# A change to a kernel

A Trainium2 kernel in raw Bass. Each change is traced through the code before it is run; then its result is given, and at the end why.

## The inputs

The reference program's inputs, by name, type and shape:

~~~text
x: float32 [16, 128, 128]
ctx_1024: float32 [16, 77, 128]
L0_ffn_gate_w: float32 [16, 128]
L0_ffn_w_gate: float32 [16, 128, 64]
L0_ffn_w_up: float32 [16, 128, 64]
L0_ffn_w_down: float32 [16, 64, 128]
L0_ffn_ws_gate: float32 [128, 64]
L0_ffn_ws_up: float32 [128, 64]
L0_ffn_ws_down: float32 [64, 128]
~~~

## The kernel

This version passes the check below.

~~~python
from contextlib import ExitStack
import concourse.bass as bass
from concourse import mybir
def xattn_moe_kernel(nc, x, ctx_kv, ctx_t, gate_t, w_gate, w_up, w_down, ws_gu, ws_down, eye, eye16, spread01, out):
    f32 = mybir.dt.float32
    f32r = mybir.dt.float32r
    bf16 = mybir.dt.bfloat16
    ALU = mybir.AluOpType
    ACT = mybir.ActivationFunctionType
    S, B, H = x.shape
    C = ctx_kv.shape[0]
    E, M = gate_t.shape[1], ws_down.shape[0]
    GB = 4
    NG = B // GB
    T = GB * S
    PAIRS = E // 2
    SLOTS = PAIRS + 1
    LAG = 3
    ABUF = 4
    EPS = 1e-5
    TOPK_EPS = 1e-20
    ROUTE_SCALE = 2.5
    TOP = 2
    ABSENT = -3.0
    RPARTS = 3
    BN6, BN2 = 6, 2
    MAX8 = 8
    es = ExitStack()
    with es:
        def sb(name, shape, dt):
            return es.enter_context(nc.sbuf_tensor(name, shape, dt))
        def psum(name):
            return es.enter_context(nc.psum_tensor(name, [128, 512], f32))
        def sem(name):
            return es.enter_context(nc.semaphore(name))
        xs = sb("xs", [S, B, H], f32)
        cs = sb("cs", [C, B, H], f32)
        xn1 = sb("xn1", [S, B, H], f32)
        xn1T = sb("xn1T", [H, 2, GB, S], f32)
        csT = sb("csT", [H, B, C], f32)
        gel = sb("gel", [C, 2, GB, S], f32)
        xn2 = sb("xn2", [S, GB, H], f32)
        xn2T = sb("xn2T", [H, T], f32)
        xH = sb("xH", [H, B * S], f32r)
        xL = sb("xL", [H, B * S], f32r)
        wraw = sb("wraw", [H, 3, E * M], f32)
        wH = sb("wH", [H, 3, E * M], f32r)
        wL = sb("wL", [H, 3, E * M], f32r)
        shraw = sb("shraw", [H, 2 * M], f32)
        shH = sb("shH", [H, 2 * M], f32r)
        shL = sb("shL", [H, 2 * M], f32r)
        shd = sb("shd", [128, H], f32)
        gwT = sb("gwT", [H, E], f32)
        silu_s = sb("silu_s", [128, 2, T], f32)
        gated = sb("gated", [128, 2, T], f32)
        act = sb("act", [128, ABUF, T], f32)
        actH = sb("actH", [128, ABUF, T], f32r)
        actL = sb("actL", [128, ABUF, T], f32r)
        sh_silu = sb("sh_silu", [128, T], f32)
        sh_act = sb("sh_act", [128, T], f32)
        yT = sb("yT", [H, T], f32)
        st1 = sb("st1", [S, B, BN6], f32)
        mv1 = sb("mv1", [S, B, BN2], f32)
        rs1 = sb("rs1", [S, B], f32)
        ve1 = sb("ve1", [S, B], f32)
        nb1 = sb("nb1", [S, B], f32)
        st2 = sb("st2", [S, GB, BN6], f32)
        mv2 = sb("mv2", [S, GB, BN2], f32)
        rs2 = sb("rs2", [S, GB], f32)
        ve2 = sb("ve2", [S, GB], f32)
        epsc = sb("epsc", [S, GB], f32)
        mhalf = sb("mhalf", [S, B], f32)
        SC = E + MAX8 - TOP
        score = sb("score", [S, GB, SC], f32)
        top8 = sb("top8", [S, GB, MAX8], f32)
        top2 = sb("top2", [S, GB, MAX8], f32)
        picked = sb("picked", [S, GB, SC], f32)
        rsum = sb("rsum", [S, GB], f32)
        rinv = sb("rinv", [S, GB], f32)
        r1 = sb("r1", [S, GB, E], f32)
        r2 = sb("r2", [S, GB, E], f32)
        r3 = sb("r3", [S, GB, E], f32)
        rparts = sb("rparts", [S, GB, 128], bf16)
        routeT = sb("routeT", [RPARTS * E, T], bf16)
        spread = sb("spread", [RPARTS * E, PAIRS, 2, M], bf16)
        warm = sb("warm", [S, 2], f32)
        identf = sb("identf", [128, 128], f32)
        identb = sb("identb", [128, 128], bf16)
        pG = [psum("pG0"), psum("pG1")]
        pU = [psum("pU0"), psum("pU1")]
        pR = [psum("pR0"), psum("pR1")]
        pY = psum("pY")
        pA = psum("pA")
        ld_x = [sem(f"ld_x{g}") for g in range(NG)]
        ld_c0 = sem("ld_c0")
        ld_c = sem("ld_c")
        ld_ct0 = sem("ld_ct0")
        ld_ct = sem("ld_ct")
        ld_gw = sem("ld_gw")
        ld_eye = sem("ld_eye")
        ld_eye16 = sem("ld_eye16")
        ld_spread = sem("ld_spread")
        ld_sh = sem("ld_sh")
        ld_shd = sem("ld_shd")
        ld_w = [sem(f"ld_w{i}") for i in range(3)]
        pool_seq = sem("pool_seq")
        dve_seq = sem("dve_seq")
        score_pad = sem("score_pad")
        warm_in = sem("warm_in")
        mv1_ok = sem("mv1_ok")
        rs1_ok = sem("rs1_ok")
        xn1_ok = sem("xn1_ok")
        xn1_ps = sem("xn1_ps")
        xn1T_ok = sem("xn1T_ok")
        h_ps = sem("h_ps")
        gel_ok = sem("gel_ok")
        att_ps = sem("att_ps")
        x1_ok = sem("x1_ok")
        whi_ok = sem("whi_ok")
        wlo_ok = sem("wlo_ok")
        mv2_ok = sem("mv2_ok")
        rs2_ok = sem("rs2_ok")
        xn2_ok = sem("xn2_ok")
        xn2_ps = sem("xn2_ps")
        xn2T_ok = sem("xn2T_ok")
        xH_ok = sem("xH_ok")
        xL_ok = sem("xL_ok")
        lg_ps = sem("lg_ps")
        score_ok = sem("score_ok")
        rp_ok = sem("rp_ok")
        rt_ps = sem("rt_ps")
        rt_ok = sem("rt_ok")
        gate_ps = sem("gate_ps")
        up_ps = sem("up_ps")
        r_ps = sem("r_ps")
        silu_ok = sem("silu_ok")
        gated_ok = sem("gated_ok")
        act_ok = sem("act_ok")
        actH_ok = sem("actH_ok")
        actL_ok = sem("actL_ok")
        y_ps = sem("y_ps")
        yT_ok = sem("yT_ok")
        yt_ps = sem("yt_ps")
        y_ok = sem("y_ok")
        st_out = sem("st_out")
        xn1T_v = [xn1T[:, i] for i in range(2)]
        gel_v = [gel[:, i] for i in range(2)]
        def bcast(ap2, n):
            return ap2.unsqueeze(2).to_broadcast([S, GB, n])
        block = es.enter_context(nc.Block())
        @block.sync
        def _(sp):
            def load_x(b0, b1, done):
                sp.dma_start(xs[:, b0:b1, :], x[:, b0:b1, :]).then_inc(done, 16)
            load_x(0, GB, ld_x[0])
            load_x(GB, 2 * GB, ld_x[1])
            sp.dma_start(csT[:, 0:GB, :], ctx_t[:, 0:GB, :]).then_inc(ld_ct0, 16)
            load_x(2 * GB, 3 * GB, ld_x[2])
            sp.dma_start(cs[:, 0:GB, :], ctx_kv[:, 0:GB, :]).then_inc(ld_c0, 16)
            load_x(3 * GB, B, ld_x[3])
            sp.dma_start(csT[:, GB:B, :], ctx_t[:, GB:B, :]).then_inc(ld_ct, 16)
            sp.dma_start(cs[:, GB:B, :], ctx_kv[:, GB:B, :]).then_inc(ld_c, 16)
            sp.dma_start(wraw[:, 1], w_up).then_inc(ld_w[1], 16)
            sp.dma_start(shd[M:2 * M, :], ws_down).then_inc(ld_shd, 16)
            sp.dma_start(wraw[:, 2], w_down).then_inc(ld_w[2], 16)
            def store(g):
                sp.wait_ge(y_ok, g + 1)
                sp.dma_start(out[:, bass.ds(g * GB, GB), :], xs[:, bass.ds(g * GB, GB), :]).then_inc(st_out, 16)
            with sp.Fori(0, NG) as g:
                store(g)
            sp.wait_ge(st_out, 16 * NG)
        @block.gpsimd
        def _(pool):
            seq = [0]
            def chain(ins):
                seq[0] += 1
                ins.then_inc(pool_seq, 1)
                pool.wait_ge(pool_seq, seq[0])
            pool.memset(epsc[:, :], EPS)
            chain(pool.memset(mhalf[:, :], -0.5))
            def rstd(var, ve, rs, n, ready, at, done):
                pool.wait_ge(ready, at)
                chain(pool.tensor_scalar(ve, var, EPS, None, op0=ALU.add))
                pool.tensor_tensor(rs, ve, mhalf[:, 0:n], ALU.pow).then_inc(done, 1)
            for g in range(NG):
                b0, b1 = g * GB, (g + 1) * GB
                rstd(mv1[:, b0:b1, 1], ve1[:, b0:b1], rs1[:, b0:b1], GB, mv1_ok, g + 1, rs1_ok)
            def w_lo(lo, raw, hi, n):
                pool.wait_ge(whi_ok, n)
                pool.tensor_tensor(lo, raw, hi.bitcast(f32), ALU.subtract).then_inc(wlo_ok, 1)
            def x_lo(g):
                pool.wait_ge(xH_ok, g + 1)
                pool.tensor_tensor(xL[:, bass.ds(g * T, T)], xn2T[:, :], xH[:, bass.ds(g * T, T)].bitcast(f32),
                                   ALU.subtract).then_inc(xL_ok, 1)
            def ln2_rstd(g):
                rstd(mv2[:, :, 1], ve2[:, :], rs2[:, :], GB, mv2_ok, g + 1, rs2_ok)
            def act_lo(g, k):
                i = (k - 1) % ABUF
                pool.wait_ge(actH_ok, g * PAIRS + k)
                pool.tensor_tensor(actL[:, i], act[:, i], actH[:, i].bitcast(f32), ALU.subtract).then_inc(actL_ok, 1)
            w_lo(shL[:, :], shraw[:, :], shH[:, :], 1)
            w_lo(wL[:, 0], wraw[:, 0], wH[:, 0], 2)
            ln2_rstd(0)
            w_lo(wL[:, 1], wraw[:, 1], wH[:, 1], 3)
            w_lo(wL[:, 2], wraw[:, 2], wH[:, 2], 4)
            act_lo(0, 1)
            def slots(g, nxt):
                for k in range(3, SLOTS):
                    act_lo(g, k - 1)
                    if nxt and k == 3:
                        pool_ln2(g + 1)
                    if nxt and k == 6:
                        x_lo(g + 1)
                if nxt:
                    act_lo(g, SLOTS - 1)
                    act_lo(g + 1, 1)
            seq_at = seq[0]
            def pool_ln2(g):
                pool.wait_ge(mv2_ok, g + 1)
                pool.tensor_tensor(ve2[:, :], mv2[:, :, 1], epsc[:, :], ALU.add).then_inc(pool_seq, 1)
                pool.wait_ge(pool_seq, g + seq_at)
                pool.tensor_tensor(rs2[:, :], ve2[:, :], mhalf[:, 0:GB], ALU.pow).then_inc(rs2_ok, 1)
            with pool.Fori(0, NG - 1) as g:
                slots(g, True)
            slots(NG - 1, False)
        @block.scalar
        def _(a):
            a.dma_start(identf[:, :], eye).then_inc(ld_eye, 16)
            a.dma_start(shraw[:, :], ws_gu).then_inc(ld_sh, 16)
            a.dma_start(wraw[:, 0], w_gate).then_inc(ld_w[0], 16)
            a.dma_start(gwT[:, :], gate_t).then_inc(ld_gw, 16)
            a.dma_start(identb[:, :], eye16).then_inc(ld_eye16, 16)
            a.dma_start(spread[:, :, :, :], spread01).then_inc(ld_spread, 16)
            a.wait_ge(warm_in, 1)
            a.activation(warm[:, 1:2], warm[:, 0:1], ACT.Gelu_apprx_tanh)
            def evac(g):
                a.wait_ge(xn1_ps, g + 1)
                a.copy(xn1T_v[g % 2], pG[g % 2][:, :].rearrange("h (b s) -> h b s", s=S)).then_inc(xn1T_ok, 1)
            def gelu(g):
                a.wait_ge(h_ps, g + 1)
                a.activation(gel_v[g % 2], pU[g % 2][0:C, :].rearrange("c (b s) -> c b s", s=S),
                             ACT.Gelu_apprx_tanh).then_inc(gel_ok, 1)
            def w_hi(hi, raw, loaded):
                a.wait_ge(loaded, 16)
                a.copy(hi, raw).then_inc(whi_ok, 1)
            def x_hi(g):
                a.wait_ge(xn2T_ok, g + 1)
                a.copy(xH[:, bass.ds(g * T, T)], xn2T[:, :]).then_inc(xH_ok, 1)
            def sigmoid(g):
                a.wait_ge(lg_ps, g + 1)
                a.activation(score[:, :, 0:E], pA[:, 0:GB * E].rearrange("s (b e) -> s b e", e=E),
                             ACT.Sigmoid).then_inc(score_ok, 1)
            def silu(g, k):
                a.wait_ge(gate_ps, g * SLOTS + k + 1)
                if k == 0:
                    a.activation(sh_silu[M:2 * M, :], pU[0][0:M, :], ACT.Silu).then_inc(silu_ok, 1)
                else:
                    i = (k - 1) % 2
                    a.activation(silu_s[:, i], pG[i][:, :], ACT.Silu).then_inc(silu_ok, 1)
            def act_hi(g, k):
                i = (k - 1) % ABUF
                a.wait_ge(act_ok, g * PAIRS + k)
                a.copy(actH[:, i], act[:, i]).then_inc(actH_ok, 1)
            def y_copy(g):
                a.wait_ge(y_ps, g + 1)
                a.copy(yT[:, :], pY[:, :]).then_inc(yT_ok, 1)
            evac(0)
            w_hi(shH[:, :], shraw[:, :], ld_sh)
            gelu(0)
            evac(1)
            w_hi(wH[:, 0], wraw[:, 0], ld_w[0])
            gelu(1)
            evac(2)
            w_hi(wH[:, 1], wraw[:, 1], ld_w[1])
            gelu(2)
            evac(3)
            w_hi(wH[:, 2], wraw[:, 2], ld_w[2])
            gelu(3)
            x_hi(0)
            sigmoid(0)
            silu(0, 0)
            silu(0, 1)
            silu(0, 2)
            act_hi(0, 1)
            def slots(g, nxt):
                for k in range(3, SLOTS):
                    silu(g, k)
                    act_hi(g, k - 1)
                    if nxt and k == 6:
                        x_hi(g + 1)
                        sigmoid(g + 1)
                if nxt:
                    silu(g + 1, 0)
                    act_hi(g, SLOTS - 1)
                    silu(g + 1, 1)
                    y_copy(g)
                    silu(g + 1, 2)
                    act_hi(g + 1, 1)
                else:
                    y_copy(g)
            with a.Fori(0, NG - 1) as g:
                slots(g, True)
            slots(NG - 1, False)
        @block.vector
        def _(v):
            seq = [0]
            def chain(ins, base=None):
                seq[0] += 1
                ins.then_inc(dve_seq, 1)
                v.wait_ge(dve_seq, seq[0] if base is None else base + seq[0])
            v.memset(warm[:, 0:1], 0.0).then_inc(warm_in, 1)
            v.memset(rparts[:, :, :], 0.0)
            v.memset(score[:, :, E:SC], ABSENT)
            v.memset(top2[:, :, TOP:MAX8], ABSENT).then_inc(score_pad, 1)
            def ln_apply(dst, src, mv, rs):
                return v.tensor_scalar(dst, src, mv, rs, op0=ALU.subtract, op1=ALU.mult)
            def ln1_stats(b0, b1):
                for b in range(b0, b1):
                    if b % GB == 0:
                        v.wait_ge(ld_x[b // GB], 16)
                    last = v.bn_stats(st1[:, b, :], xs[:, b, :])
                chain(last)
                for b in range(b0, b1):
                    last = v.bn_aggr(mv1[:, b, :], st1[:, b, :])
                last.then_inc(mv1_ok, 1)
            def ln1_apply(g):
                v.wait_ge(mv1_ok, g + 1)
                v.wait_ge(rs1_ok, g + 1)
                for b in range(g * GB, (g + 1) * GB):
                    ln_apply(xn1[:, b, :], xs[:, b, :], mv1[:, b, 0:1], rs1[:, b:b + 1]).then_inc(xn1_ok, 1)
            ln1_stats(0, GB)
            ln1_stats(GB, 2 * GB)
            ln1_apply(0)
            ln1_stats(2 * GB, 3 * GB)
            ln1_apply(1)
            ln1_stats(3 * GB, B)
            ln1_apply(2)
            ln1_apply(3)
            def residual(g):
                v.wait_ge(att_ps, g + 1)
                sl = xs[:, g * GB:(g + 1) * GB, :]
                v.tensor_tensor(sl, pR[g % 2][:, :].rearrange("s (b h) -> s b h", h=H), sl, ALU.add).then_inc(x1_ok, 1)
            def ln2_stats(g, ch):
                for b in range(GB):
                    last = v.bn_stats(st2[:, b, :], xs[:, bass.ds(g * GB + b, 1), :])
                ch(last)
            def ln2_aggregate():
                for b in range(GB):
                    last = v.bn_aggr(mv2[:, b, :], st2[:, b, :])
                last.then_inc(mv2_ok, 1)
            def ln2_apply(g):
                v.wait_ge(rs2_ok, g + 1)
                for b in range(GB):
                    ln_apply(xn2[:, b, :], xs[:, bass.ds(g * GB + b, 1), :], mv2[:, b, 0:1],
                             rs2[:, b:b + 1]).then_inc(xn2_ok, 1)
            def ln2_evac(g):
                v.wait_ge(xn2_ps, g + 1)
                v.tensor_copy(xn2T[:, :], pA[:, :]).then_inc(xn2T_ok, 1)
            def route_a(g, ch):
                v.wait_ge(score_pad, 1)
                v.wait_ge(score_ok, g + 1)
                for b in range(GB):
                    last = v.max(top8[:, b, :], score[:, b, 0:E])
                ch(last)
                ch(v.tensor_copy(top2[:, :, 0:TOP], top8[:, :, 0:TOP]))
                v.scalar_tensor_tensor(rsum[:, :], top8[:, :, 0], TOPK_EPS, top8[:, :, 1], op0=ALU.add, op1=ALU.add)
                for b in range(GB):
                    last = v.match_replace(picked[:, b, :], top2[:, b, :], score[:, b, :], ABSENT)
                ch(last)
            def route_b(g, ch):
                v.reciprocal(rinv[:, :], rsum[:, :])
                ch(v.scalar_tensor_tensor(r1[:, :, :], picked[:, :, 0:E], 0.0, score[:, :, 0:E],
                                          op0=ALU.is_lt, op1=ALU.mult))
                part = [rparts[:, :, c * E:(c + 1) * E] for c in range(RPARTS)]
                v.scalar_tensor_tensor(part[0], r1[:, :, :], ROUTE_SCALE, bcast(rinv[:, :], E),
                                       op0=ALU.mult, op1=ALU.mult)
                ch(v.scalar_tensor_tensor(r2[:, :, :], r1[:, :, :], ROUTE_SCALE, bcast(rinv[:, :], E),
                                          op0=ALU.mult, op1=ALU.mult))
                v.tensor_tensor(part[1], r2[:, :, :], part[0], ALU.subtract)
                ch(v.tensor_tensor(r3[:, :, :], r2[:, :, :], part[0], ALU.subtract))
                v.tensor_tensor(part[2], r3[:, :, :], part[1], ALU.subtract).then_inc(rp_ok, 1)
            def route_evac(g):
                v.wait_ge(rt_ps, g + 1)
                v.tensor_copy(routeT[:, :], pA[0:RPARTS * E, 0:T // 2].bitcast(bf16)).then_inc(rt_ok, 1)
            def gate_up(g, k):
                v.wait_ge(silu_ok, g * SLOTS + k + 1)
                if k == 0:
                    v.tensor_tensor(sh_act[M:2 * M, :], pU[0][M:2 * M, :], sh_silu[M:2 * M, :],
                                    ALU.mult).then_inc(gated_ok, 1)
                else:
                    i = (k - 1) % 2
                    v.wait_ge(up_ps, g * PAIRS + k)
                    v.tensor_tensor(gated[:, i], pU[i][:, :], silu_s[:, i], ALU.mult).then_inc(gated_ok, 1)
            def apply_route(g, k):
                i, j = (k - 1) % 2, (k - 1) % ABUF
                v.wait_ge(r_ps, g * PAIRS + k)
                v.wait_ge(gated_ok, g * SLOTS + k + 1)
                v.tensor_tensor(act[:, j], pR[i][:, :], gated[:, i], ALU.mult).then_inc(act_ok, 1)
            def out_add(g):
                v.wait_ge(yt_ps, g + 1)
                sl = xs[:, bass.ds(g * GB, GB), :]
                v.tensor_tensor(sl, pA[:, :].rearrange("s (b h) -> s b h", h=H), sl, ALU.add).then_inc(y_ok, 1)
            residual(0)
            v.wait_ge(x1_ok, 1)
            ln2_stats(0, chain)
            ln2_aggregate()
            residual(1)
            ln2_apply(0)
            ln2_evac(0)
            residual(2)
            v.wait_ge(xH_ok, 1)
            v.tensor_tensor(xL[:, 0:T], xn2T[:, :], xH[:, 0:T].bitcast(f32), ALU.subtract).then_inc(xL_ok, 1)
            route_a(0, chain)
            route_b(0, chain)
            gate_up(0, 0)
            route_evac(0)
            residual(3)
            gate_up(0, 1)
            apply_route(0, 1)
            gate_up(0, 2)
            apply_route(0, 2)
            v.wait_ge(x1_ok, NG)
            before = seq[0]
            PER = 7
            def slots(g, nxt):
                seq[0] = before
                def ch(ins):
                    chain(ins, g * PER)
                for k in range(3, SLOTS):
                    if nxt and k == 3:
                        ln2_stats(g + 1, ch)
                    if nxt and k == 7:
                        route_a(g + 1, ch)
                        route_b(g + 1, ch)
                        assert seq[0] == before + PER, seq[0] - before
                    gate_up(g, k)
                    if nxt and k == 3:
                        ln2_aggregate()
                    if nxt and k == 4:
                        ln2_apply(g + 1)
                    if nxt and k == 5:
                        ln2_evac(g + 1)
                    if nxt and k == 8:
                        route_evac(g + 1)
                    apply_route(g, k)
                if nxt:
                    gate_up(g + 1, 0)
                    gate_up(g + 1, 1)
                    apply_route(g + 1, 1)
                    gate_up(g + 1, 2)
                    apply_route(g + 1, 2)
                out_add(g)
            with v.Fori(0, NG - 1) as g:
                slots(g, True)
            slots(NG - 1, False)
        @block.tensor
        def _(pe):
            def transposes1(g):
                if g >= 2:
                    pe.wait_ge(xn1T_ok, g - 1)
                for b in range(GB):
                    pe.wait_ge(xn1_ok, g * GB + b + 1)
                    last = pe.transpose(pG[g % 2][:, b * S:(b + 1) * S], xn1[:, g * GB + b, :], identf[:, :])
                last.then_inc(xn1_ps, 1)
            def attend(g):
                if g <= 1:
                    pe.wait_ge(ld_ct if g else ld_ct0, 16)
                pe.wait_ge(xn1T_ok, g + 1)
                if g >= 2:
                    pe.wait_ge(gel_ok, g - 1)
                for b in range(GB):
                    last = pe.matmul(pU[g % 2][0:C, b * S:(b + 1) * S], csT[:, g * GB + b, :],
                                     xn1T_v[g % 2][:, b, :], start=True, stop=True)
                last.then_inc(h_ps, 1)
            def attend_out(g):
                if g <= 1:
                    pe.wait_ge(ld_c if g else ld_c0, 16)
                pe.wait_ge(gel_ok, g + 1)
                if g >= 2:
                    pe.wait_ge(x1_ok, g - 1)
                for b in range(GB):
                    last = pe.matmul(pR[g % 2][:, b * H:(b + 1) * H], gel_v[g % 2][:, b, :], cs[:, g * GB + b, :],
                                     start=True, stop=True)
                last.then_inc(att_ps, 1)
            def ln2_transposes(g):
                for b in range(GB):
                    pe.wait_ge(xn2_ok, g * GB + b + 1)
                    last = pe.transpose(pA[:, b * S:(b + 1) * S], xn2[:, b, :], identf[:, :])
                last.then_inc(xn2_ps, 1)
            def logits(g):
                pe.wait_ge(xn2T_ok, g + 1)
                for b in range(GB):
                    last = pe.matmul(pA[:, b * E:(b + 1) * E], xn2T[:, b * S:(b + 1) * S], gwT[:, :],
                                     start=True, stop=True)
                last.then_inc(lg_ps, 1)
            def route_transposes(g):
                pe.wait_ge(rp_ok, g + 1)
                pAb = pA[:, 0:T // 2].bitcast(bf16)
                for b in range(GB):
                    last = pe.transpose(pAb[:, b * S:(b + 1) * S], rparts[:, b, :], identb[:, :])
                last.then_inc(rt_ps, 1)
            def three(dst, hi, lo, g):
                th, tl = xH[:, bass.ds(g * T, T)], xL[:, bass.ds(g * T, T)]
                pe.matmul(dst, hi, th, start=True, stop=False)
                pe.matmul(dst, hi, tl, start=False, stop=False)
                return pe.matmul(dst, lo, th, start=False, stop=True)
            def up_gate(g, k, waits=True, between=None):
                if k == 0:
                    if waits:
                        pe.wait_ge(gated_ok, g * SLOTS - 1)
                    pe.wait_ge(xL_ok, g + 1)
                    three(pU[0][:, :], shH[:, :], shL[:, :], g).then_inc(gate_ps, 1)
                    return
                q, i = k - 1, (k - 1) % 2
                c0 = q * 2 * M
                if k >= 2:
                    pe.wait_ge(gated_ok, g * SLOTS + k - 1)
                three(pG[i][:, :], wH[:, 0, c0:c0 + 2 * M], wL[:, 0, c0:c0 + 2 * M], g).then_inc(gate_ps, 1)
                if k == 1:
                    spread_route(g, k, waits)
                if between:
                    between()
                if k == 1:
                    pe.wait_ge(gated_ok, g * SLOTS + 1)
                three(pU[i][:, :], wH[:, 1, c0:c0 + 2 * M], wL[:, 1, c0:c0 + 2 * M], g).then_inc(up_ps, 1)
                if k > 1:
                    spread_route(g, k, waits)
            def spread_route(g, k, waits=True):
                if k == 1:
                    pe.wait_ge(rt_ok, g + 1)
                if waits:
                    pe.wait_ge(act_ok, g * PAIRS + k - 2)
                else:
                    pe.wait_ge(x1_ok, NG - 2 + k)
                pe.matmul(pR[(k - 1) % 2][:, :], spread[:, k - 1].rearrange("e a m -> e (a m)"), routeT[:, :],
                          start=True, stop=True).then_inc(r_ps, 1)
            def down(g, k, waits=True, direct=False):
                if k == 0:
                    pe.wait_ge(gated_ok, g * SLOTS + 1)
                    pe.matmul(pY[:, :], shd[M:2 * M, :], sh_act[M:2 * M, :], start=True, stop=False)
                    return
                i, c0 = (k - 1) % ABUF, (k - 1) * H
                if direct:
                    pe.wait_ge(act_ok, g * PAIRS + k)
                    pe.matmul(pY[:, :], wraw[:, 2, c0:c0 + H], act[:, i], start=False, stop=True).then_inc(y_ps, 1)
                    return
                dH, dL = wH[:, 2, c0:c0 + H], wL[:, 2, c0:c0 + H]
                pe.wait_ge(actH_ok, g * PAIRS + k)
                pe.matmul(pY[:, :], dH, actH[:, i], start=False, stop=False)
                pe.matmul(pY[:, :], dL, actH[:, i], start=False, stop=False)
                pe.wait_ge(actL_ok, g * PAIRS + k)
                last = pe.matmul(pY[:, :], dH, actL[:, i], start=False, stop=(k == SLOTS - 1))
                if k == SLOTS - 1:
                    last.then_inc(y_ps, 1)
            def out_transposes(g):
                pe.wait_ge(yT_ok, g + 1)
                for b in range(GB):
                    last = pe.transpose(pA[:, b * H:(b + 1) * H], yT[:, b * S:(b + 1) * S], identf[:, :])
                last.then_inc(yt_ps, 1)
            pe.wait_ge(ld_eye, 16)
            transposes1(0)
            attend(0)
            transposes1(1)
            attend_out(0)
            attend(1)
            transposes1(2)
            attend_out(1)
            attend(2)
            transposes1(3)
            ln2_transposes(0)
            attend(3)
            pe.wait_ge(ld_gw, 16)
            logits(0)
            attend_out(2)
            pe.wait_ge(wlo_ok, 1)
            up_gate(0, 0, waits=False)
            attend_out(3)
            pe.wait_ge(ld_eye16, 16)
            route_transposes(0)
            pe.wait_ge(ld_spread, 16)
            pe.wait_ge(wlo_ok, 3)
            up_gate(0, 1, waits=False)
            up_gate(0, 2, waits=False)
            pe.wait_ge(ld_shd, 16)
            pe.wait_ge(wlo_ok, 4)
            def slots(g, nxt):
                for k in range(3, SLOTS):
                    up_gate(g, k, between=(lambda: logits(g + 1)) if nxt and k == 6 else None)
                    if nxt and k == 5:
                        ln2_transposes(g + 1)
                    if nxt and k == 8:
                        route_transposes(g + 1)
                    down(g, k - LAG)
                if nxt:
                    up_gate(g + 1, 0)
                    down(g, SLOTS - 3)
                    up_gate(g + 1, 1, between=lambda: down(g, SLOTS - 2))
                    down(g, SLOTS - 1)
                    up_gate(g + 1, 2)
                    out_transposes(g)
                else:
                    down(g, SLOTS - 3)
                    down(g, SLOTS - 2)
                    down(g, SLOTS - 1, direct=True)
                    out_transposes(g)
            with pe.Fori(0, NG - 1) as g:
                slots(g, True)
            slots(NG - 1, False)
def kernel(x, ctx_1024, L0_ffn_gate_w, L0_ffn_w_gate, L0_ffn_w_up, L0_ffn_w_down, L0_ffn_ws_gate, L0_ffn_ws_up,
           L0_ffn_ws_down):
    import ml_dtypes
    import numpy as np
    import concourse.bacc as bacc
    from concourse import mybir as mb
    from concourse.bass_utils import run_bass_kernel_spmd
    x, ctx = np.asarray(x), np.asarray(ctx_1024)
    w_gate, w_up, w_down = (np.asarray(w) for w in (L0_ffn_w_gate, L0_ffn_w_up, L0_ffn_w_down))
    E, H, M = w_gate.shape
    PARTS = 3
    spread01 = np.tile(np.repeat(np.eye(E), M, axis=1), (PARTS, 1)).reshape(PARTS * E, E // 2, 2, M)
    laid_out = {
        "x": x.transpose(1, 0, 2),
        "ctx_kv": ctx.transpose(1, 0, 2),
        "ctx_t": ctx.transpose(2, 0, 1),
        "gate_t": np.asarray(L0_ffn_gate_w).T,
        "w_gate": w_gate.transpose(1, 0, 2).reshape(H, E * M),
        "w_up": w_up.transpose(1, 0, 2).reshape(H, E * M),
        "w_down": w_down.reshape(E // 2, 2 * M, H).transpose(1, 0, 2).reshape(2 * M, E // 2 * H),
        "ws_gu": np.concatenate([np.asarray(L0_ffn_ws_gate), np.asarray(L0_ffn_ws_up)], axis=1),
        "ws_down": np.asarray(L0_ffn_ws_down),
        "eye": np.eye(128, dtype=np.float32),
        "eye16": np.eye(128).astype(ml_dtypes.bfloat16),
        "spread01": spread01.astype(ml_dtypes.bfloat16),
    }
    nc = bacc.Bacc("TRN2", target_bir_lowering=False, num_devices=1)
    arrays, args = {}, []
    for name, a in laid_out.items():
        a = np.ascontiguousarray(a)
        arrays[f"in_{name}"] = a
        args.append(nc.dram_tensor(f"in_{name}", a.shape, mb.dt.from_np(a.dtype), kind="ExternalInput").ap())
    B, S, _ = x.shape
    args.append(nc.dram_tensor("out_dram", (S, B, H), mb.dt.float32, kind="ExternalOutput").ap())
    xattn_moe_kernel(nc, *args)
    r = run_bass_kernel_spmd(nc, [arrays], core_ids=[0])
    return r.results[0]["out_dram"].transpose(1, 0, 2)
~~~

## The check

Each version is built for the chip and then run in the instruction-level simulator with its race detector on. The run must end, and the outputs must be finite and agree with the reference within bounds. A version can fail by a data race, a semaphore race, a deadlock, NaN or inf, wrong values, a read of memory that it has not written, or a refusal by the build. The simulator fills memory that was never written with NaN and refuses most reads of bytes that still belong to an earlier tile.

## Change 1, to the kernel above

~~~diff
--- before.py
+++ after.py
@@ -15,6 +15,7 @@
     T = GB * S
     PAIRS = E // 2
     SLOTS = PAIRS + 1
+    WARM = [14, 2, 1, 2, 2, 2]
     LAG = 3
     ABUF = 4
     EPS = 1e-5
@@ -83,7 +84,7 @@
         rparts = sb("rparts", [S, GB, 128], bf16)
         routeT = sb("routeT", [RPARTS * E, T], bf16)
         spread = sb("spread", [RPARTS * E, PAIRS, 2, M], bf16)
-        warm = sb("warm", [S, 2], f32)
+        warm = sb("warm", [128, T // 2], f32)
         identf = sb("identf", [128, 128], f32)
         identb = sb("identb", [128, 128], bf16)
         pG = [psum("pG0"), psum("pG1")]
@@ -109,7 +110,9 @@
         warm_in = sem("warm_in")
         mv1_ok = sem("mv1_ok")
         rs1_ok = sem("rs1_ok")
+        nb1_ok = sem("nb1_ok")
         xn1_ok = sem("xn1_ok")
+        xn1a_ok = sem("xn1a_ok")
         xn1_ps = sem("xn1_ps")
         xn1T_ok = sem("xn1T_ok")
         h_ps = sem("h_ps")
@@ -145,6 +148,8 @@
         st_out = sem("st_out")
         xn1T_v = [xn1T[:, i] for i in range(2)]
         gel_v = [gel[:, i] for i in range(2)]
+        def sh_bank(g):
+            return pU[1] if isinstance(g, int) and g == 0 else pU[0]
         def bcast(ap2, n):
             return ap2.unsqueeze(2).to_broadcast([S, GB, n])
         block = es.enter_context(nc.Block())
@@ -154,15 +159,21 @@
                 sp.dma_start(xs[:, b0:b1, :], x[:, b0:b1, :]).then_inc(done, 16)
             load_x(0, GB, ld_x[0])
             load_x(GB, 2 * GB, ld_x[1])
+            sp.dma_start(identf[:, :], eye).then_inc(ld_eye, 16)
             sp.dma_start(csT[:, 0:GB, :], ctx_t[:, 0:GB, :]).then_inc(ld_ct0, 16)
             load_x(2 * GB, 3 * GB, ld_x[2])
             sp.dma_start(cs[:, 0:GB, :], ctx_kv[:, 0:GB, :]).then_inc(ld_c0, 16)
+            sp.dma_start(shraw[:, :], ws_gu).then_inc(ld_sh, 16)
             load_x(3 * GB, B, ld_x[3])
+            sp.dma_start(wraw[:, 0], w_gate).then_inc(ld_w[0], 16)
             sp.dma_start(csT[:, GB:B, :], ctx_t[:, GB:B, :]).then_inc(ld_ct, 16)
             sp.dma_start(cs[:, GB:B, :], ctx_kv[:, GB:B, :]).then_inc(ld_c, 16)
             sp.dma_start(wraw[:, 1], w_up).then_inc(ld_w[1], 16)
+            sp.dma_start(gwT[:, :], gate_t).then_inc(ld_gw, 16)
+            sp.dma_start(identb[:, :], eye16).then_inc(ld_eye16, 16)
+            sp.dma_start(spread[:, :, :, :], spread01).then_inc(ld_spread, 16)
+            sp.dma_start(wraw[:, 2], w_down).then_inc(ld_w[2], 16)
             sp.dma_start(shd[M:2 * M, :], ws_down).then_inc(ld_shd, 16)
-            sp.dma_start(wraw[:, 2], w_down).then_inc(ld_w[2], 16)
             def store(g):
                 sp.wait_ge(y_ok, g + 1)
                 sp.dma_start(out[:, bass.ds(g * GB, GB), :], xs[:, bass.ds(g * GB, GB), :]).then_inc(st_out, 16)
@@ -185,6 +196,10 @@
             for g in range(NG):
                 b0, b1 = g * GB, (g + 1) * GB
                 rstd(mv1[:, b0:b1, 1], ve1[:, b0:b1], rs1[:, b0:b1], GB, mv1_ok, g + 1, rs1_ok)
+                if g == 2:
+                    pool.wait_ge(rs1_ok, g + 1)
+                    chain(pool.tensor_tensor(nb1[:, b0:b1], mv1[:, b0:b1, 0], rs1[:, b0:b1], ALU.mult))
+                    pool.tensor_scalar(nb1[:, b0:b1], nb1[:, b0:b1], -1.0, None, op0=ALU.mult).then_inc(nb1_ok, 1)
             def w_lo(lo, raw, hi, n):
                 pool.wait_ge(whi_ok, n)
                 pool.tensor_tensor(lo, raw, hi.bitcast(f32), ALU.subtract).then_inc(wlo_ok, 1)
@@ -199,8 +214,8 @@
                 pool.wait_ge(actH_ok, g * PAIRS + k)
                 pool.tensor_tensor(actL[:, i], act[:, i], actH[:, i].bitcast(f32), ALU.subtract).then_inc(actL_ok, 1)
             w_lo(shL[:, :], shraw[:, :], shH[:, :], 1)
+            ln2_rstd(0)
             w_lo(wL[:, 0], wraw[:, 0], wH[:, 0], 2)
-            ln2_rstd(0)
             w_lo(wL[:, 1], wraw[:, 1], wH[:, 1], 3)
             w_lo(wL[:, 2], wraw[:, 2], wH[:, 2], 4)
             act_lo(0, 1)
@@ -225,14 +240,8 @@
             slots(NG - 1, False)
         @block.scalar
         def _(a):
-            a.dma_start(identf[:, :], eye).then_inc(ld_eye, 16)
-            a.dma_start(shraw[:, :], ws_gu).then_inc(ld_sh, 16)
-            a.dma_start(wraw[:, 0], w_gate).then_inc(ld_w[0], 16)
-            a.dma_start(gwT[:, :], gate_t).then_inc(ld_gw, 16)
-            a.dma_start(identb[:, :], eye16).then_inc(ld_eye16, 16)
-            a.dma_start(spread[:, :, :, :], spread01).then_inc(ld_spread, 16)
             a.wait_ge(warm_in, 1)
-            a.activation(warm[:, 1:2], warm[:, 0:1], ACT.Gelu_apprx_tanh)
+            a.activation(gel[0:C, 0, 0, 0:1], warm[0:C, 0:1], ACT.Gelu_apprx_tanh)
             def evac(g):
                 a.wait_ge(xn1_ps, g + 1)
                 a.copy(xn1T_v[g % 2], pG[g % 2][:, :].rearrange("h (b s) -> h b s", s=S)).then_inc(xn1T_ok, 1)
@@ -253,7 +262,7 @@
             def silu(g, k):
                 a.wait_ge(gate_ps, g * SLOTS + k + 1)
                 if k == 0:
-                    a.activation(sh_silu[M:2 * M, :], pU[0][0:M, :], ACT.Silu).then_inc(silu_ok, 1)
+                    a.activation(sh_silu[M:2 * M, :], sh_bank(g)[0:M, :], ACT.Silu).then_inc(silu_ok, 1)
                 else:
                     i = (k - 1) % 2
                     a.activation(silu_s[:, i], pG[i][:, :], ACT.Silu).then_inc(silu_ok, 1)
@@ -266,20 +275,24 @@
                 a.copy(yT[:, :], pY[:, :]).then_inc(yT_ok, 1)
             evac(0)
             w_hi(shH[:, :], shraw[:, :], ld_sh)
+            w_hi(wH[:, 0], wraw[:, 0], ld_w[0])
             gelu(0)
             evac(1)
-            w_hi(wH[:, 0], wraw[:, 0], ld_w[0])
+            a.wait_ge(nb1_ok, 1)
+            for b in range(2 * GB, 3 * GB):
+                a.activation(xn1[:, b, :], xs[:, b, :], ACT.Identity, bias=nb1[:, b:b + 1],
+                             scale=rs1[:, b:b + 1]).then_inc(xn1a_ok, 1)
             gelu(1)
             evac(2)
             w_hi(wH[:, 1], wraw[:, 1], ld_w[1])
             gelu(2)
             evac(3)
-            w_hi(wH[:, 2], wraw[:, 2], ld_w[2])
+            x_hi(0)
             gelu(3)
-            x_hi(0)
             sigmoid(0)
             silu(0, 0)
             silu(0, 1)
+            w_hi(wH[:, 2], wraw[:, 2], ld_w[2])
             silu(0, 2)
             act_hi(0, 1)
             def slots(g, nxt):
@@ -308,7 +321,7 @@
                 seq[0] += 1
                 ins.then_inc(dve_seq, 1)
                 v.wait_ge(dve_seq, seq[0] if base is None else base + seq[0])
-            v.memset(warm[:, 0:1], 0.0).then_inc(warm_in, 1)
+            v.memset(warm[:, :], 0.0).then_inc(warm_in, 1)
             v.memset(rparts[:, :, :], 0.0)
             v.memset(score[:, :, E:SC], ABSENT)
             v.memset(top2[:, :, TOP:MAX8], ABSENT).then_inc(score_pad, 1)
@@ -334,8 +347,6 @@
             ln1_stats(2 * GB, 3 * GB)
             ln1_apply(1)
             ln1_stats(3 * GB, B)
-            ln1_apply(2)
-            ln1_apply(3)
             def residual(g):
                 v.wait_ge(att_ps, g + 1)
                 sl = xs[:, g * GB:(g + 1) * GB, :]
@@ -385,7 +396,7 @@
             def gate_up(g, k):
                 v.wait_ge(silu_ok, g * SLOTS + k + 1)
                 if k == 0:
-                    v.tensor_tensor(sh_act[M:2 * M, :], pU[0][M:2 * M, :], sh_silu[M:2 * M, :],
+                    v.tensor_tensor(sh_act[M:2 * M, :], sh_bank(g)[M:2 * M, :], sh_silu[M:2 * M, :],
                                     ALU.mult).then_inc(gated_ok, 1)
                 else:
                     i = (k - 1) % 2
@@ -404,12 +415,13 @@
             v.wait_ge(x1_ok, 1)
             ln2_stats(0, chain)
             ln2_aggregate()
-            residual(1)
+            ln1_apply(3)
             ln2_apply(0)
             ln2_evac(0)
-            residual(2)
+            residual(1)
             v.wait_ge(xH_ok, 1)
             v.tensor_tensor(xL[:, 0:T], xn2T[:, :], xH[:, 0:T].bitcast(f32), ALU.subtract).then_inc(xL_ok, 1)
+            residual(2)
             route_a(0, chain)
             route_b(0, chain)
             gate_up(0, 0)
@@ -459,7 +471,10 @@
                 if g >= 2:
                     pe.wait_ge(xn1T_ok, g - 1)
                 for b in range(GB):
-                    pe.wait_ge(xn1_ok, g * GB + b + 1)
+                    if g == 2:
+                        pe.wait_ge(xn1a_ok, b + 1)
+                    else:
+                        pe.wait_ge(xn1_ok, (g if g < 2 else 2) * GB + b + 1)
                     last = pe.transpose(pG[g % 2][:, b * S:(b + 1) * S], xn1[:, g * GB + b, :], identf[:, :])
                 last.then_inc(xn1_ps, 1)
             def attend(g):
@@ -504,23 +519,23 @@
                 pe.matmul(dst, hi, th, start=True, stop=False)
                 pe.matmul(dst, hi, tl, start=False, stop=False)
                 return pe.matmul(dst, lo, th, start=False, stop=True)
-            def up_gate(g, k, waits=True, between=None):
+            def up_gate(g, k, waits=True, between=None, route=True):
                 if k == 0:
                     if waits:
                         pe.wait_ge(gated_ok, g * SLOTS - 1)
                     pe.wait_ge(xL_ok, g + 1)
-                    three(pU[0][:, :], shH[:, :], shL[:, :], g).then_inc(gate_ps, 1)
+                    three(sh_bank(g)[:, :], shH[:, :], shL[:, :], g).then_inc(gate_ps, 1)
                     return
                 q, i = k - 1, (k - 1) % 2
                 c0 = q * 2 * M
-                if k >= 2:
+                if k >= 2 and waits:
                     pe.wait_ge(gated_ok, g * SLOTS + k - 1)
                 three(pG[i][:, :], wH[:, 0, c0:c0 + 2 * M], wL[:, 0, c0:c0 + 2 * M], g).then_inc(gate_ps, 1)
-                if k == 1:
+                if k == 1 and route:
                     spread_route(g, k, waits)
                 if between:
                     between()
-                if k == 1:
+                if k == 1 and route:
                     pe.wait_ge(gated_ok, g * SLOTS + 1)
                 three(pU[i][:, :], wH[:, 1, c0:c0 + 2 * M], wL[:, 1, c0:c0 + 2 * M], g).then_inc(up_ps, 1)
                 if k > 1:
@@ -557,29 +572,42 @@
                 for b in range(GB):
                     last = pe.transpose(pA[:, b * H:(b + 1) * H], yT[:, b * S:(b + 1) * S], identf[:, :])
                 last.then_inc(yt_ps, 1)
+            zero16 = warm[:, :].bitcast(bf16)
+            def keep_warm(n):
+                for _ in range(n):
+                    pe.matmul(pY[:, :], zero16[:, 0:128], zero16, start=True, stop=True)
+            pe.wait_ge(warm_in, 1)
+            keep_warm(WARM[0])
             pe.wait_ge(ld_eye, 16)
             transposes1(0)
+            keep_warm(WARM[1])
             attend(0)
             transposes1(1)
+            keep_warm(WARM[2])
             attend_out(0)
             attend(1)
+            keep_warm(WARM[3])
             transposes1(2)
             attend_out(1)
             attend(2)
             transposes1(3)
+            attend_out(2)
             ln2_transposes(0)
             attend(3)
             pe.wait_ge(ld_gw, 16)
             logits(0)
-            attend_out(2)
+            keep_warm(WARM[4])
             pe.wait_ge(wlo_ok, 1)
             up_gate(0, 0, waits=False)
             attend_out(3)
+            pe.wait_ge(wlo_ok, 3)
+            up_gate(0, 1, waits=False, route=False)
             pe.wait_ge(ld_eye16, 16)
             route_transposes(0)
+            keep_warm(WARM[5])
             pe.wait_ge(ld_spread, 16)
-            pe.wait_ge(wlo_ok, 3)
-            up_gate(0, 1, waits=False)
+            spread_route(0, 1, waits=False)
+            pe.wait_ge(gated_ok, 1)
             up_gate(0, 2, waits=False)
             pe.wait_ge(ld_shd, 16)
             pe.wait_ge(wlo_ok, 4)
~~~

### Trace

1. The hunks, in order.
- `WARM = [14, 2, 1, 2, 2, 2]`, a list of counts.
- `warm` grows from [S, 2] to [128, T // 2] f32.
- New semaphores `nb1_ok` and `xn1a_ok`.
- `sh_bank(g)`: `pU[1]` for the Python integer 0, otherwise `pU[0]`.
- SP queue: takes the loads of `identf`, `shraw`, `wraw[:, 0]`, `gwT`, `identb` and `spread`. The scalar queue loses them.
- Pool: `nb1` for group 2. `ln2_rstd(0)` moves ahead of the second `w_lo`.
- Scalar: the table warm-up writes one column of `gel`. Silu k=0 reads `sh_bank(g)`. Order changes: `wH[:, 0]` earlier, four Identity activations writing `xn1`, `x_hi(0)` before `gelu(3)`, `wH[:, 2]` later.
- Vector: full `warm` memset. `ln1_apply(2)` removed, `ln1_apply(3)` moved, `residual(1)` and `residual(2)` moved. `gate_up` k=0 reads `sh_bank(g)`.
- PE: new waits in `transposes1`, a `route` flag, `keep_warm` into `pY`, `attend_out(2)` earlier, `up_gate(0, 1)` before `route_transposes(0)`.

2. Shapes. The four `ld_x` groups and `GB = 4` give NG = 4 and B = 16. A PSUM tile of 512 columns written as 4 blocks of S gives S = 128 and T = 512. So `warm` is [128, 256] f32, and its bf16 view is [128, 512]. `keep_warm` uses a 128-column stationary operand and a 512-column moving operand into the 512 fp32 columns of `pY`, which is one bank. Both operands are bf16 in SBUF. `pe.wait_ge(warm_in, 1)` follows the memset of all of `warm`, so the bytes are written. `down(0, 0)` later opens `pY` with `start=True` on the same engine, so the zero products leave nothing behind.

3. The scalar warm-up writes `gel[0:C, 0, 0, 0:1]`. Can it collide with `gelu(0)`? Between them lie `evac(0)` with `xn1T_ok`, then `attend(0)` waiting for that value, then `h_ps`, which `gelu(0)` awaits. ScalarE's queue is strict FIFO, and the semaphore trip goes round through PE. Closed.

4. `nb1` on Pool, g = 2. `rstd` waits `mv1_ok >= 3` and increments `rs1_ok` to 3. `pool.wait_ge(rs1_ok, g + 1)` then waits for 3, so `rs1` has landed. The product is chained before the in-place multiply by -1.0, which increments `nb1_ok`. `seq_at = seq[0]` is read afterwards, so the extra chain is counted. `pool_ln2(1)` adds one increment and waits for `seq_at + 1`. Closed.

5. Identity activations, b = 8..11: `bias=nb1`, `scale=rs1`, both [128, 1] pointers, which ScalarE takes. `nb1_ok` covers `rs1` (same Pool chain), `mv1`, and through `mv1_ok` the load `ld_x[2]`. The value is x*rs - mean*rs, the same normalisation. PE waits `xn1a_ok` 1..4. For g = 3 it waits `2 * GB + b + 1` = 9..12, and Vector now increments `xn1_ok` for groups 0, 1 and 3, reaching 12. `residual(2)` overwrites `xs[:, 8:12]` only after `att_ps >= 3`, which needs `gel_ok >= 3`, after the Identities on ScalarE. Closed.

6. Is there a cycle?
- PE `transposes1(2)` needs `xn1a_ok`; ScalarE reaches it after `evac(1)`, which needs `transposes1(1)`, already issued.
- PE `transposes1(3)` needs `ln1_apply(3)`, which follows `residual(0)`; that needs `attend_out(0)`, earlier on PE.
- `attend_out(2)` needs `gel_ok >= 3` and `x1_ok >= 1`, both from earlier work.
- `x_hi(0)` needs `xn2T_ok`, hence `ln2_transposes(0)`, which precedes `attend(3)` on PE. `attend(3)` needs `evac(3)`, which precedes `x_hi(0)`.
- `wlo_ok >= 3` needs `whi_ok` 3, from before `gelu(2)`. `whi_ok` 4 follows `silu(0, 1)`, whose `gate_ps` 2 comes from the early `up_gate(0, 1)`.
No cycle appears.

7. Reused banks in the prologue.
- `up_gate(0, 1)` gate half writes `pG[0]`: `evac(2)` finished, since `attend(2)` awaited `xn1T_ok` 3.
- Its up half writes `pU[0]` with the gated wait skipped: last reader `gelu(2)`, and `attend_out(2)` awaited `gel_ok` 3. The shared expert no longer occupies `pU[0]`. Closed.
- `spread_route(0, 1)` writes `pR[0]`: it waits `x1_ok >= 3`, i.e. `residual(2)`. Closed.
- `up_gate(0, 2)` writes `pG[1]` (`evac(3)` done by `xn1T_ok` 4) and `pU[1]` after `pe.wait_ge(gated_ok, 1)`. Closed.

8. `up_gate(0, 0)` now does `three(sh_bank(g)[:, :], ...)`, so it writes all of `pU[1]`. Who last used `pU[1]`? `attend(3)` writes `pU[g % 2]` = `pU[1]` and increments `h_ps` to 4. `gelu(3)` on ScalarE reads `pU[1]` and increments `gel_ok` to 4. What holds PE back between them?
- `pe.wait_ge(ld_gw, 16)`: a load.
- `logits(0)`: `xn2T_ok >= 1`, from Vector `ln2_evac(0)`.
- `keep_warm(2)`: no wait.
- `pe.wait_ge(wlo_ok, 1)`: Pool `shL`, from `whi_ok` 1, very early on ScalarE.
- `pe.wait_ge(xL_ok, g + 1)`: `xL_ok >= 1`.
`waits=False` skips `gated_ok`. The wait `gel_ok >= 4` sits in `attend_out(3)`, after this write.

9. Does `xL_ok` imply `gelu(3)`? Vector's xL subtraction awaits `xH_ok >= 1`, from `x_hi(0)`. ScalarE's order is now `evac(3)`, `x_hi(0)`, `gelu(3)`. So `xH_ok` fires before `gelu(3)`. `residual(1)` ahead of it needs `att_ps` 2 only; `residual(2)` comes after. The most PE knows of ScalarE is `x_hi(0)`, one instruction short. Before the change `gelu(3)` preceded `x_hi(0)`, and the target was `pU[0]`.

10. So ScalarE's read of `pU[1]` in `gelu(3)` and PE's `start=True` write of `pU[1]` in `up_gate(0, 0)` are unordered, a write after a read across two engines. In-order queues on each engine do not link them. The Trainium skill's PSUM page says that two engines on one bank and quadrant at once raise `PSUM_COLLISION`, with no arbitration. The data values may still come out right if `gelu(3)` happens to finish first, but no semaphore says so.

11. Remaining places. `silu(0, 0)` and `gate_up(0, 0)` read `sh_bank(0)` = `pU[1]`, matching the write. In the loop `g + 1` is a loop value, so all three users choose `pU[0]`. The count of `x1_ok` still reaches 4. Each moved load keeps its own semaphore.

12. The one fault found is the missing order between `gelu(3)` and `up_gate(0, 0)` on `pU[1]`. It holds in the semaphore graph whatever the timing, so the race detector should report it. No deadlock or uninitialised read precedes it. The forecast is a data race on that bank.

Verdict before the run: it fails with a data race (chance of passing: 5 in 100).

### Result

The version failed with a data race.

~~~text
PsumBankConflict: PSUM bank conflict (core 0): PE WRITE(pU1) and the earlier Activation READ(pU1) both use PSUM bank 3, partitions 0-31, and nothing orders them: the earlier instruction is Activation instruction #17 and engine PE is only synchronized with Activation instructions through #16.
Prior Instruction I-235 : ACT Activation wait:S[h_ps]>=4 out=[dt.float32@gel_set+512:[[1024, 77], [1, 512]]] in=[dt.float32@pU1_set:[[512, 77], [1, 512]], 0, 1, 0] func=ActivationFunctionType.Gelu_apprx_tanh  update:S[gel_ok]++1
Current Instruction I-865 :  PE Matmult wait:S[xL_ok]>=1 out=[dt.float32@pU1_set:[[512, 128], [1, 512]]] in=[dt.float32r@xH_set:[[2048, 128], [1, 512]], dt.float32r@shH_set:[[128, 128], [1, 128]]] start_tensor_calc=True stop_tensor_calc=False tile_size=(128, 128) tile_position=(0, 0) 
~~~

## Trying a fix

Steps 8 to 10 found it: Activation #17 is `gelu(3)`, #16 is `x_hi(0)`, and the matmul writing `pU1` waits only `xL_ok` >= 1. PE needs `gel_ok` >= 4 before `up_gate(0, 0)`; waiting there keeps the new ScalarE order.

~~~diff
--- before.py
+++ after.py
@@ -599,4 +599,5 @@
             keep_warm(WARM[4])
             pe.wait_ge(wlo_ok, 1)
+            pe.wait_ge(gel_ok, 4)
             up_gate(0, 0, waits=False)
             attend_out(3)
~~~

The fourth `gel_ok` increment comes from `gelu(3)`, so its read of `pU[1]` ends before the write. The wait cannot deadlock: `gelu(3)` needs `attend(3)`, `evac(3)` and `x_hi(0)`, all fed by work earlier on PE, and `attend_out(3)` awaited the same value anyway. Later uses of `pU[1]` pass through `gated_ok`. No count changes; the remaining risk is a second fault hidden behind this one, and none was found in the other reused banks. Chance of passing: 92 in 100.

The patched version passed the check.

The run confirms that the wait removes the reported conflict, and the check found no other fault behind it; the patched version was not run on a chip. The patch cures the fault: `gel_ok` at 4 is the completion of the bank's last read. It gives up only the possible overlap of `gelu(3)` with the shared-expert matmuls. The same wait inside `attend_out(3)` is now redundant, and the code shows no other place to mend.

## Why change 1 failed

The deciding rule is that two engines which use one PSUM bank and quadrant need an order between them. It stands in the message and in the Trainium skill's PSUM page, which says that an overlap raises `PSUM_COLLISION` and mostly gives the reader wrong data, so the hazard is real on a chip. Before the change the target was `pU[0]`, and `gelu(3)` preceded `x_hi(0)`, so `xL_ok` also implied that read.

The trace in hindsight. Steps 8 and 9 decided it: they list the waits before `up_gate(0, 0)` and show where PE's knowledge of ScalarE stops. Recounted, these hold: `xn1_ok` reaches 12 over groups 0, 1 and 3; `transposes1(3)` waits for 9 to 12; `spread_route(0, 1)` waits for `x1_ok` >= 3; `whi_ok` 3 is raised before `gelu(2)`. The first result bears out step 10. The patched version leaves the bank choice and ScalarE's order alone, so its pass supports the closures in steps 5 to 7.

To carry over. When a PSUM tile is moved to another bank, or the evacuating engine's instructions are reordered, find the bank's last reader and check that a wait placed before the new write covers that very instruction, not the one in front of it.
